# Ring depths and step schedule of a raw-Bass kNN-hypergraph kernel: key, transpose and threshold buffers resized, with releases, scatters, gathers, widenings and projection drains moved to other steps

A Trainium2 kernel in raw Bass, reviewed for correctness before it was run.

## The reference

~~~python
import numpy as np
import jax
import jax.numpy as jnp
def _softmax(x, axis=-1):
    return jax.nn.softmax(x, axis=axis)
def _gelu(x):
    return jax.nn.gelu(x, approximate=True)
def _silu(x):
    return jax.nn.silu(x)
def _sigmoid(x):
    return jax.nn.sigmoid(x)
def _layernorm(x, axis=-1, eps=1e-05):
    m = jnp.mean(x, axis=axis, keepdims=True)
    v = jnp.var(x, axis=axis, keepdims=True)
    return (x - m) / jnp.sqrt(v + eps)
def _scatter_add(tgt, idx, src, axis=0):
    return tgt.at[idx].add(src)
def _segment_sum(src, seg, n):
    return jax.ops.segment_sum(src, seg, n)
kernel_name = 'mk_conv_preact_d1_conv_nchw256_r2_ec796a'
def setup_inputs(seed: int=0):
    np.random.seed(seed)
    _w = jnp.asarray
    def _rec_inputs():
        import jax
        import jax.numpy as jnp
        _gk = jax.random.key(seed)
        x = -0.0002928 + 1 * jax.random.normal(jax.random.fold_in(_gk, 1), (4, 128, 32, 32), jnp.float32)
        return x
    x = _rec_inputs()
    def _L0_conv_setup():
        import jax, jax.numpy as jnp
        import numpy as np
        THRESHOLD = 10.0
        K = 24
        EPS = 1e-09
        BN_EPS = 1e-05
        key = jax.random.key(seed)
        k0, k1, k2, k3 = jax.random.split(key, 4)
        B, C, H, W = (4, 128, 32, 32)
        x = jax.random.normal(k0, (B, C, H, W), jnp.float32)
        fc_w = jax.random.normal(k1, (C, C), jnp.float32) * (1.0 / np.sqrt(C))
        fc_b = jax.random.normal(k2, (C,), jnp.float32) * 0.01
        dist_w = jax.random.normal(k3, (32, C), jnp.float32) * (1.0 / np.sqrt(C))
        bn_gamma = jnp.ones((C,), jnp.float32)
        bn_beta = jnp.zeros((C,), jnp.float32)
        return {'x': x, 'fc_w': fc_w, 'fc_b': fc_b, 'dist_w': dist_w, 'bn_gamma': bn_gamma, 'bn_beta': bn_beta}
    _L0_conv_all = _L0_conv_setup()
    _L0_conv_in = {k: v for k, v in _L0_conv_all.items() if k in ('fc_w', 'fc_b', 'dist_w', 'bn_gamma', 'bn_beta')}
    del _L0_conv_all
    return {'x': x, 'L0_conv_fc_w': _L0_conv_in['fc_w'], 'L0_conv_fc_b': _L0_conv_in['fc_b'], 'L0_conv_dist_w': _L0_conv_in['dist_w'], 'L0_conv_bn_gamma': _L0_conv_in['bn_gamma'], 'L0_conv_bn_beta': _L0_conv_in['bn_beta']}
def reference(x, L0_conv_fc_w, L0_conv_fc_b, L0_conv_dist_w, L0_conv_bn_gamma, L0_conv_bn_beta):
    import jax
    import jax.numpy as jnp
    def _L0_conv_ref(x, fc_w, fc_b, dist_w, bn_gamma, bn_beta):
        import jax, jax.numpy as jnp
        import numpy as np
        THRESHOLD = 10.0
        K = 24
        EPS = 1e-09
        BN_EPS = 1e-05
        B, C, H, W = x.shape
        N = H * W
        x_flat = x.reshape(B, C, N).transpose(0, 2, 1)
        emb = jnp.einsum('bnc,ec->bne', x_flat, dist_w)
        sq = jnp.sum(emb * emb, axis=-1)
        d2 = sq[:, :, None] + sq[:, None, :] - 2.0 * jnp.einsum('bne,bme->bnm', emb, emb)
        dist = jnp.sqrt(jnp.clip(d2, 0.0))
        _, idx = jax.lax.top_k(-dist, K)
        bi = jnp.arange(B)[:, None, None]
        ni = jnp.arange(N)[None, :, None]
        knn_mask = jnp.zeros((B, N, N), bool).at[bi, ni, idx].set(True)
        adj = knn_mask & (dist <= THRESHOLD)
        adj = adj | jnp.eye(N, dtype=bool)[None]
        adj_f = adj.astype(x.dtype)
        X_lin = x_flat @ fc_w.T + fc_b
        Dv = jnp.clip(jnp.sum(adj_f, axis=2), EPS, None)
        De = jnp.clip(jnp.sum(adj_f, axis=1), EPS, None)
        H_De_inv = adj_f / De[:, None, :]
        S = H_De_inv @ adj_f.transpose(0, 2, 1) / Dv[:, :, None]
        out_flat = S @ X_lin + x_flat
        out = out_flat.transpose(0, 2, 1).reshape(B, C, H, W)
        mean = jnp.mean(out, axis=(0, 2, 3))
        var = jnp.var(out, axis=(0, 2, 3))
        o = (out - mean[None, :, None, None]) * jax.lax.rsqrt(var[None, :, None, None] + BN_EPS)
        o = o * bn_gamma[None, :, None, None] + bn_beta[None, :, None, None]
        return o * jax.nn.sigmoid(o)
    def _gn(v, G=32, eps=1e-05):
        B_, C_, H_, W_ = v.shape
        g = v.reshape(B_, G, C_ // G, H_, W_)
        m = jnp.mean(g, axis=(2, 3, 4), keepdims=True)
        s = jnp.var(g, axis=(2, 3, 4), keepdims=True)
        return ((g - m) / jnp.sqrt(s + eps)).reshape(v.shape)
    def _ln_c(v, eps=1e-06):
        m = jnp.mean(v, axis=1, keepdims=True)
        s = jnp.var(v, axis=1, keepdims=True)
        return (v - m) / jnp.sqrt(s + eps)
    def _ln_t(v, eps=1e-05):
        m = jnp.mean(v, axis=-1, keepdims=True)
        s = jnp.var(v, axis=-1, keepdims=True)
        return (v - m) / jnp.sqrt(s + eps)
    def _to_tokens(v):
        B_, C_, H_, W_ = v.shape
        return v.reshape(B_, C_, H_ * W_).transpose(0, 2, 1)
    def _from_tokens(t, like):
        B_, C_, H_, W_ = like.shape
        return t.transpose(0, 2, 1).reshape(B_, C_, H_, W_)
    x = x + _L0_conv_ref(_gn(x), L0_conv_fc_w, L0_conv_fc_b, L0_conv_dist_w, L0_conv_bn_gamma, L0_conv_bn_beta)
    return x
_drawn_inputs = setup_inputs
def setup_inputs(seed=0):
    import zlib
    import numpy as np
    out = dict(_drawn_inputs(seed))
    spreads = {'L0_conv_bn_gamma': (1.0, 0.2), 'L0_conv_bn_beta': (0.0, 0.1)}
    factors = {}
    for name, (base, spread) in spreads.items():
        noise = np.random.default_rng([zlib.crc32(name.encode()), seed]).standard_normal(out[name].shape)
        drawn = base * np.exp(spread * noise) if base else spread * noise
        out[name] = jnp.asarray(drawn.astype(out[name].dtype))
    for name, factor in factors.items():
        out[name] = (out[name] * factor).astype(out[name].dtype)
    return out
~~~

## The kernel before

This version passed the check below.

Parts that the change does not touch are left out, as marked.

~~~python
from contextlib import ExitStack
import concourse.bass as bass
from concourse import mybir
from concourse.alu_op_type import AluOpType as ALU
import numpy as np
ACT = mybir.ActivationFunctionType
AX = mybir.AxisListType
F32 = mybir.dt.float32
BF16 = mybir.dt.bfloat16
F32R = mybir.dt.float32r
I32 = mybir.dt.int32
P = 128
B, C, N, E = 4, 128, 1024, 32
TILES = N // P
ALL = B * TILES
HALF = N // 2
TH = TILES // 2
PIECES = 3
T_PIECES = 2
NEAREST = 24
CHUNK = 64
CHUNKS = N // CHUNK
GROUP = 4
GN_EPS, BN_EPS, DEG_EPS = 1e-5, 1e-5, 1e-9
assert GN_EPS == BN_EPS
KEYS = 8
HS = TILES
THRS = 4
FLAGS = 4
XBUFS = 3
AHEAD = 4
SCALE_STEP = 3
EMB_STEPS = {1: 1, 5: 2, 10: 3}
X_MIDDLE = {0: (0, 0), 1: (0, 1), 4: (1, 0), 5: (1, 1), 10: (2, 0), 12: (2, 1), 20: (3, 0), 21: (3, 1)}
X_LOW = {0: (0, 0), 1: (0, 1), 4: (1, 0), 5: (1, 1), 11: (2, 0), 13: (2, 1), 20: (3, 0), 21: (3, 1)}
WIDEN_STEPS = {6: (0, 1), 7: (2, 3), 8: (4, 5), 10: (6,), 11: (7,)}
X_STEPS = {0: [(0, 0), (0, 1)], 3: [(1, 0)], 4: [(1, 1)], 8: [(2, 0)], 9: [(2, 1)], 18: [(3, 0), (3, 1)]}
T_BLOCKS = HALF // (C + 1)
T_BANKS = -(-TILES // T_BLOCKS)
ROWS = E + 2
SECOND = P // 2
LAST_IN = -float(np.nextafter(np.float32(100), np.float32(200))) / 2
FIRST_OUT = -float(np.nextafter(np.float32(-2 * LAST_IN), np.float32(200))) / 2
UNDER = 2 * P - 0.5
UNDER_LAST = P - 0.5
UNDER_BITS = int(np.float32(UNDER).view(np.int32))
UNDER_LAST_BITS = int(np.float32(UNDER_LAST).view(np.int32))
STEEP = 2.0 ** 80
KEY_SCALE = float(np.nextafter(np.float32(1), np.float32(0))) * STEEP
SELF_NOISE = 2.0 ** -11
SELF_MOST = 49.0
LOWEST = -3.0e38
HIGHEST = -1.0e-20
C_GROUP, C_IDENT, C_SQ, C_LR = 0, P, 2 * P, 3 * P
C_ONE = C_LR + 4
C_END = C_ONE + 1
# ... lines 57 to 70 left out
def build(nc, x, fc_wT, fc_b, dist_wide, gamma, beta, const, norm_rows, inv_rows, out):
    ctx = ExitStack()
    with ctx:
        def sb(name, shape, dt=F32):
            return ctx.enter_context(nc.sbuf_tensor(name, shape, dt))
        def ps(name, shape, dt=F32):
            return ctx.enter_context(nc.psum_tensor(name, shape, dt))
        def sem(name):
            return ctx.enter_context(nc.semaphore(name))
# ... lines 80 to 107 left out
        xp = sb("xp", [P, XBUFS, TILES, PIECES * C + 1], BF16)
        key = sb("key", [P, KEYS, N])
        cand = sb("cand", [P, 2, CHUNKS, 8])
        cwork = sb("cwork", [P, 2, CHUNKS * 8 + 8])
        top = sb("top", [P, THRS, 3, 8])
        bound = sb("bound", [P, THRS])
        marks = sb("marks", [P, THRS], BF16)
        one_b = sb("one_b", [P, 1], BF16)
        most = sb("most", [P, 1])
        least = sb("least", [P, 1])
        work = sb("work", [P, N])
        H = sb("H", [P, HS, N], BF16)
        HT = sb("HT", [P, TILES, TILES, P], BF16)
        wide = sb("wide", [P, 2, TILES, HALF], F32R)
        cs = sb("cs", [P, B, TILES])
        rdv = sb("rdv", [P, B, TILES])
        rde = sb("rde", [P, TILES])
        t32 = sb("t32", [P, N])
        tp = sb("tp", [P, T_PIECES, N], F32R)
        dvb = sb("dvb", [P, 2, N])
        prod = sb("prod", [P, 2, HALF])
        bn_st = sb("bn_st", [P, B * 2 + 1, 6])
        bn_mv = sb("bn_mv", [P, 2])
        centre = sb("centre", [P, 2])
        bn_s = sb("bn_s", [P, 4])
        pg = ps("pg", [P, 2, HALF])
        pt = ps("pt", [P, T_BANKS, HALF])
        po = ps("po", [P, 2, HALF])
        misc = ps("misc", [P, HALF])
        names = ("const_in d_in w_in x_in0 x_in1 x_in23 out_done setup ones_cols gstat gmean gdm gvar gsd gscale "
                 "xn0_ready xn_ready filled drained po_filled po_drained e_sq n_filled l_made r_made norm_out "
                 "x_hi x_res x_mid "
                 "x_lo limited signed marked flagged flag_read noise_made key_used h_ready h_used t_scaled t_hi "
                 "t_lo widened widened_last gvar_in bn_var rdv_ready rdv_out dvb_in spread dvb_made o_ready o_used y_ready step slow_step stats_done bn_sd "
                 "bn_affine silu_done summed filler_set").split()
        s = {n: sem("s_" + n) for n in names}
        norm_in = [sem(f"s_norm_in{b}") for b in range(B)]
        ht_in = [sem(f"s_ht_in{t}") for t in range(TILES)]
        def x_cols(b, t, q, wide=C):
            at = q * C + (q > 0)
            return xp[:, b % XBUFS, t, at:at + wide]
        T_GROUPS = [[(0, 3), (3, 1)], [(4, 2), (6, 2)]]
        def flag_at(g):
            row = g % FLAGS * (P // FLAGS)
            return misc[row:row + 1, 0:1]
        def least_at(g):
            row = g % FLAGS * (P // FLAGS)
            return least[row:row + 1, 0:1]
        g_sums = [misc, misc, pt[:, 0, :]]
        block = ctx.enter_context(nc.Block())
        first_pairs = [("key", 0, t) for t in range(AHEAD)]
        def pairs_of_step(b, t):
            got = []
            k = b * TILES + t + AHEAD
            if k < ALL:
                got.append(("key", k // TILES, k % TILES))
            if (B - 1, 0) in X_STEPS.get(b * TILES + t, []):
                got.append(("x", B - 1, 0))
            return got
        pair = {f: p for p, f in enumerate(first_pairs + [f for b in range(B) for t in range(TILES)
                                                           for f in pairs_of_step(b, t)])}
        po_pair = {("emb", 0): 0, ("x", 0): 1, ("emb", 1): 2, ("x", 1): 3, ("emb", 2): 4, ("x", 2): 5, ("emb", 3): 6}
        def x_bank(b, h):
            return (po if ("x", b) in po_pair else pg)[:, h, :]
        GATHER = {(b, t): (b - 1, n) for b in range(1, B)
                  for t, n in ((4, 8), (5, 8), (6, 8), (7, 8))[:3 if b == B - 1 else 4]}
        GATHER.update({(B - 1, 4): (B - 2, 12), (B - 1, 5): (B - 2, 12)})
        GROUPS = [(a, a + 1) for a in range(0, ALL - 6, 2)] + [(a,) for a in range(ALL - 6, ALL)]
        LEAD = {g[0]: i for i, g in enumerate(GROUPS)}
        TAIL_OF = {g[-1]: i for i, g in enumerate(GROUPS)}
        RELEASE = {k: [] for k in range(ALL + 1)}
        RELEASE.update({g[1] + 2: [g] for g in GROUPS if len(g) == 2})
        RELEASE.update({ALL - 4: [(ALL - 6,)], ALL - 3: [(ALL - 5,)], ALL - 2: [(ALL - 4,)],
                        ALL - 1: [(ALL - 3,), (ALL - 2,)], ALL: [(ALL - 1,)]})
        SCATTER = {k: [] for k in range(ALL)}
        for a in range(0, ALL - 6, 2):
            SCATTER[a + 4] += [a]
            SCATTER[a + 4 if (a + 2) % TILES == 0 else a + 5] += [a + 1]
        SCATTER[ALL - 3] += [ALL - 6]
        SCATTER[ALL - 2] += [ALL - 5]
        SCATTER[ALL - 1] += [ALL - 4]
        WIDEN = {k: [] for k in range(ALL)}
        for b in range(B):
            for t, tiles in WIDEN_STEPS.items():
                if b * TILES + t < ALL:
                    WIDEN[b * TILES + t] += [b * TILES + i for i in tiles]
        WIDEN[ALL - 1] += [ALL - 4, ALL - 3]
        def parts(b):
            return [(0, HALF), (HALF, 3 * HALF // 2), (3 * HALF // 2, N)] if b == B - 1 else [(0, HALF), (HALF, N)]
        def out_bank(b, i):
            a, z = parts(b)[i]
            return (pt if b == B - 1 else po)[:, i, 0:z - a]
        SILUS = [(b, a, z) for b in range(B) for a, z in ([(0, HALF), (HALF, N)] if b == 0 else
                                                          parts(b) if b == B - 1 else [(0, N)])]
        SUMS = [(b, a, z) for b in range(B) for a, z in parts(b)]
        def silus_before(b, z):
            return 1 + [sb == b and sa < z <= sz for sb, sa, sz in SILUS].index(True)
        @block.sync
        def _(sp):
            sp.dma_start(x_sb[:, 0, 0:HALF], x[0, :, 0:HALF]).then_inc(s["x_in0"], 16)
            sp.dma_start(cst[:, :], const).then_inc(s["const_in"], 16)
            sp.wait_ge(s["x_in0"], 32)
            sp.dma_start(x_sb[:, 1, :], x[1]).then_inc(s["x_in1"], 16)
            sp.dma_start(x_sb[:, 2:B, :], x[2:B].rearrange("b c n -> c b n")).then_inc(s["x_in23"], 16)
            def norms_out(b):
                sp.wait_ge(s["r_made"], b + 1)
                sp.dma_start(norm_rows[b, :].rearrange("(h n) -> h n", h=2),
                             right[E:SECOND + E + 1:SECOND, b % 2, :]).then_inc(s["norm_out"], 16)
            def norms_in(b):
                sp.wait_ge(s["norm_out"], 16 * (b + 1))
                sp.dma_start(nsq[:, b, :], norm_rows[b, :].rearrange("(t p) -> p t", p=P),
                             allow_slow_non_contiguous=True).then_inc(norm_in[b], 16)
            def inverse_out(b):
                sp.wait_ge(s["rdv_ready"], b + 1)
                sp.dma_start(inv_rows[b, :].rearrange("(t p) -> p t", p=P), rdv[:, b, :],
                             allow_slow_non_contiguous=True).then_inc(s["rdv_out"], 16)
            def inverse_in(b):
                if b > 1:
                    sp.wait_ge(s["o_used"], 2 * (b - 1))
                sp.wait_ge(s["rdv_out"], 16 * (b + 1))
                sp.dma_start(dvb[:, b % 2, :], inv_rows[b:b + 1, :].to_broadcast([P, N])).then_inc(s["dvb_in"], 16)
            def transpose(b, t):
                k = b * TILES + t
                if b > 0:
                    sp.wait_ge(s["widened"], k - TILES + 1)
                sp.wait_ge(s["h_ready"], k + 1)
                sp.dma_start_transpose(HT[:, t, :, :], H[:, k % HS, :]).then_inc(ht_in[t], 16)
            norms_out(0)
            norms_in(0)
            norms_out(1)
            norms_in(1)
            for b in range(B):
                for t in range(TILES):
                    transpose(b, t)
                    if b > 0 and t == 0:
                        inverse_in(b - 1)
                    for step, image in EMB_STEPS.items():
                        if image > 1 and b * TILES + t == step - 1:
                            norms_out(image)
                        if image > 1 and b * TILES + t == step:
                            norms_in(image)
                    if t == TILES - 1 and b < B - 1:
                        inverse_out(b)
            for i, (b, a, z) in enumerate(SUMS):
                sp.wait_ge(s["summed"], i + 1)
                sp.dma_start(out[b, :, a:z], y[:, b, a:z]).then_inc(s["out_done"], 16)
            sp.wait_ge(s["out_done"], 16 * len(SUMS))
        @block.tensor
        def _(pe):
# ... lines 257 to 271 left out
            def embed(b):
                pe.wait_ge(s["d_in"], 16)
                if b > 0:
                    pe.wait_ge(s["xn_ready"], b)
                else:
                    pe.wait_ge(s["xn0_ready"], 2)
                for h in range(2):
# ... lines 279 to 284 left out
            def norms(b):
                pe.wait_ge(s["e_sq"], b + 1)
                for h in range(2):
# ... lines 288 to 292 left out
                    mm.then_inc(s["n_filled"], 1)
            def fill_x(b, h):
                if b == 0:
                    pe.wait_ge(s["w_in"], 16 * 4)
                if ("x", b) in po_pair:
                    po_free(("x", b), h)
                else:
                    bank_free(pair["x", b, 0], h)
                for i in range(TH):
                    n = h * HALF + i * P
                    mm = pe.matmul(x_bank(b, h)[:, i * C:(i + 1) * C], xn[:, b, n:n + P], wT[:, :], start=True, stop=True,
                                   skip_group_check=True)
                mm.then_inc(s["po_filled" if ("x", b) in po_pair else "filled"], 1)
            def fill_key(b, t):
                p = pair["key", b, t]
# ... lines 308 to 316 left out
            def flag(k):
                pe.wait_ge(s["marked"], k + 1)
                if k in LEAD and LEAD[k] >= FLAGS:
                    pe.wait_ge(s["flag_read"], LEAD[k] - FLAGS + 1)
                g = LEAD[k] if k in LEAD else LEAD[k - 1]
                pe.matmul(flag_at(g), marks[:, k % THRS:k % THRS + 1], one_b[:, :], start=k in LEAD,
                          stop=k in TAIL_OF, skip_group_check=True).then_inc(s["flagged"], 1)
            def scatter(k):
# ... lines 325 to 333 left out
                for j in range(TILES):
                    lhs = H[:, k % HS, j * P:(j + 1) * P]
                    at = j % T_BLOCKS * (C + 1)
                    for q in range(PIECES):
                        wide = C + 1 if q == 0 else C
                        mm = pe.matmul(pt[:, j // T_BLOCKS, at:at + wide], lhs, x_cols(b, t, q, wide),
                                       start=(t == 0 and j % T_BLOCKS == 0 and q == 0),
                                       stop=(t == TILES - 1 and q == PIECES - 1), skip_group_check=True)
                mm.then_inc(s["h_used"], 1)
            gathered = [0] * B
            def gather(b, n):
                for i in range(gathered[b], gathered[b] + n):
                    part, q, j = i // (T_PIECES * TILES), i // TILES % T_PIECES, i % TILES
                    a, z = parts(b)[part]
                    h = a // HALF
                    if i == 0 and b == 0:
                        for hh in range(2):
                            pe.wait_ge(s["po_drained"], 2 * po_pair["emb", B - 1] + hh + 1)
                    if q == 0 and j == 0:
                        if 0 < b < B - 1:
                            pe.wait_ge(s["o_used"], 2 * (b - 1) + part + 1)
                        pe.wait_ge(s["widened"], min(b * TILES + z // P, ALL - 1))
                        if b == B - 1 and z == N:
                            pe.wait_ge(s["widened_last"], 2)
                    if part == 0 and j % TH == 0:
                        pe.wait_ge(s[("t_hi", "t_lo")[q]], 2 * b + j // TH + 1)
                    mm = pe.matmul(out_bank(b, part), tp[:, q, j * C:(j + 1) * C], wide[:, h, j, a - h * HALF:z - h * HALF],
                                   start=(j == 0 and q == 0), stop=(j == TILES - 1 and q == T_PIECES - 1),
                                   skip_group_check=True)
                    if q == T_PIECES - 1 and j == TILES - 1:
                        mm.then_inc(s["o_ready"], 1)
                gathered[b] += n
            def spread_inverse(b):
                pe.wait_ge(s["rdv_ready"], b + 1)
                for h in range(2):
                    pe.wait_ge(s["drained"], 2 * (len(pair) - 1) + h + 1)
                    for i in range(TH):
                        t = h * TH + i
                        mm = pe.matmul(pg[:, h, i * P:(i + 1) * P], rdv[:, b, t:t + 1].to_broadcast([P, P]), ident,
                                       start=True, stop=True, skip_group_check=True)
# ... lines 374 to 394 left out
            for h in range(2):
                fill_x(0, h)
            group_means(2, 2, B)
            keep_busy(3)
            for b in range(B):
                for t in range(TILES):
                    k = b * TILES + t
                    if k + AHEAD < ALL:
                        fill_key((k + AHEAD) // TILES, (k + AHEAD) % TILES)
                    early = k >= ALL - 3
                    if early:
                        flag(k - 1)
                    for kk in SCATTER[k]:
                        scatter(kk)
                    if k in EMB_STEPS:
                        embed(EMB_STEPS[k])
                    if k - 1 in EMB_STEPS:
                        norms(EMB_STEPS[k - 1])
                    for bb, h in X_STEPS.get(k, []):
                        if bb > 0:
                            fill_x(bb, h)
                    if k == 1:
                        group_variances(2, 2, B)
                    if (b, t) in GATHER:
                        gather(*GATHER[b, t])
                    if k > 0 and not early:
                        flag(k - 1)
                    if k < 4:
                        keep_busy(3)
            flag(ALL - 1)
            scatter(ALL - 3)
            scatter(ALL - 2)
            scatter(ALL - 1)
            spread_inverse(B - 1)
            gather(B - 1, len(parts(B - 1)) * T_PIECES * TILES)
        @block.scalar
        def _(act):
# ... lines 432 to 468 left out
            def drain_x(b, h):
                cols = slice(h * HALF, (h + 1) * HALF)
                if ("x", b) in po_pair:
                    act.wait_ge(s["po_filled"], 2 * po_pair["x", b] + h + 1)
                else:
                    act.wait_ge(s["filled"], 2 * pair["x", b, 0] + h + 1)
                if b > 0:
                    act.wait_ge(s["x_lo"], 2 * (b - 1) + h + 1)
                if b >= XBUFS:
                    act.wait_ge(s["h_used"], TILES * (b - XBUFS + 1))
                act.activation(x32[:, cols], x_bank(b, h), ACT.Copy).then_inc(s["x_hi"], 1)
                act.wait_ge(s["x_hi"], 4 * b + 2 * h + 1)
                act.sem_inc(s["po_drained" if ("x", b) in po_pair else "drained"], 1)
                act.activation(x_cols(b, slice(h * TH, (h + 1) * TH), 0),
                               x32[:, cols].rearrange("p (t c) -> p t c", c=C), ACT.Copy).then_inc(s["x_hi"], 1)
            def drain_key(b, t):
                p = pair["key", b, t]
                k = b * TILES + t
                for h, cols in halves():
                    act.wait_ge(s["filled"], 2 * p + h + 1)
                    if h == 0 and k >= KEYS:
                        act.wait_ge(s["key_used"], k - KEYS + 1)
                    act.activation(key[:, k % KEYS, cols], pg[:, h, :], ACT.Copy).then_inc(s["drained"], 1)
            def adjacency(k):
                b, t = divmod(k, TILES)
                act.wait_ge(s["limited"], k + 1)
                if k >= HS:
                    act.wait_ge(s["h_used"], k - HS + 1)
                    act.wait_ge(ht_in[k % HS], 16 * (k // HS))
                act.activation(H[:, k % HS, :], key[:, k % KEYS, :], ACT.Sigmoid, scale=KEY_SCALE,
                               bias=bound[:, k % THRS:k % THRS + 1], accum_out=cs[:, b, t:t + 1]).then_inc(s["signed"], 1)
            def mark(k):
                b, t = divmod(k, TILES)
                act.wait_ge(s["signed"], k + 1)
                if k == 0:
                    act.wait_ge(s["setup"], 5)
                if k >= THRS:
                    act.wait_ge(s["flagged"], k - THRS + 1)
                act.activation(marks[:, k % THRS:k % THRS + 1], cs[:, b, t:t + 1], ACT.Sigmoid, scale=-STEEP,
                               bias=most[:, :]).then_inc(s["marked"], 1)
            def t_high(b):
                if b > 0:
                    act.wait_ge(s["o_ready"], 2 * b)
                for h, cols in halves():
                    act.wait_ge(s["t_scaled"], 2 * b + h + 1)
                    act.activation(tp[:, 0, cols], t32[:, cols], ACT.Copy).then_inc(s["t_hi"], 1)
            def widen_last():
                act.wait_ge(ht_in[TILES - 1], 16 * B)
                act.activation(wide[:, 1, TH:TILES, HALF - P:HALF], HT[:, TILES - 1, TH:TILES, :], ACT.Copy)\
                    .then_inc(s["widened_last"], 1)
            def spread_copy(b):
                for h, cols in halves():
                    act.wait_ge(s["spread"], h + 1)
                    act.activation(dvb[:, b % 2, cols], pg[:, h, :], ACT.Copy).then_inc(s["dvb_made"], 1)
            group_sd(0, 0, 1)
            squares(0)
            first_operands()
            drain_key(0, 0)
            group_sd(1, 1, 2)
            drain_key(0, 1)
            drain_key(0, 2)
            act.activation(warm[:, :], eps_col[:, :], ACT.Sigmoid)
            drain_key(0, 3)
            for b in range(B):
                for t in range(TILES):
                    k = b * TILES + t
                    if k > 0:
                        adjacency(k - 1)
                        mark(k - 1)
                    if k - 2 in EMB_STEPS:
                        operands(EMB_STEPS[k - 2], 1)
                    if b > 0 and t == SCALE_STEP + 1:
                        t_high(b - 1)
                    if k + AHEAD < ALL:
                        drain_key((k + AHEAD) // TILES, (k + AHEAD) % TILES)
                    if k in EMB_STEPS:
                        squares(EMB_STEPS[k])
                    if k - 1 in EMB_STEPS:
                        operands(EMB_STEPS[k - 1], 0)
                    for bb, h in X_STEPS.get(k, []):
                        drain_x(bb, h)
            adjacency(ALL - 1)
            mark(ALL - 1)
            t_high(B - 1)
            widen_last()
            spread_copy(B - 1)
            act.activation(warm[:, :], eps_col[:, :], ACT.Silu)
            act.wait_ge(s["bn_affine"], 2)
            for b, a, z in SILUS:
                act.activation(y[:, b, a:z], y[:, b, a:z], ACT.Silu, scale=bn_s[:, 2:3],
                               bias=bn_s[:, 3:4]).then_inc(s["silu_done"], 1)
        @block.gpsimd
        def _(pool):
# ... lines 562 to 572 left out
            def x_piece(b, h, q):
                return x_cols(b, slice(h * TH, (h + 1) * TH), q)
            def x_middle(b, h):
                pool.wait_ge(s["x_hi"], 4 * b + 2 * h + 2)
# ... lines 577 to 579 left out
                pool.tensor_copy(x_piece(b, h, 1), x_tiles(xr32, h)).then_inc(s["x_mid"], 1)
            def x_low(b, h):
                pool.wait_ge(s["x_mid"], 2 * b + h + 1)
                pool.tensor_tensor(x_piece(b, h, 2), x_tiles(xr32, h), x_piece(b, h, 1), ALU.subtract)\
                    .then_inc(s["x_lo"], 1)
            def t_low(b):
                for h, cols in halves():
                    pool.wait_ge(s["t_hi"], 2 * b + h + 1)
                    pool.tensor_tensor(tp[:, 1, cols], t32[:, cols], tp[:, 0, cols].bitcast(F32), ALU.subtract)\
                        .then_inc(s["t_lo"], 1)
            def widen(k):
                b, t = divmod(k, TILES)
                pool.wait_ge(ht_in[t], 16 * (b + 1))
                if b > 0 and t % TH == 0:
                    pool.wait_ge(s["o_ready"], 2 * (b - 1) + t // TH + 1)
                pool.tensor_copy(wide[:, t // TH, :, t % TH * P:(t % TH + 1) * P], HT[:, t, :, :]).then_inc(s["widened"], 1)
            def widen_last():
                pool.wait_ge(ht_in[TILES - 1], 16 * B)
                pool.tensor_copy(wide[:, 1, 0:TH, HALF - P:HALF], HT[:, TILES - 1, 0:TH, :]).then_inc(s["widened_last"], 1)
            def residual(b, h):
                pool.wait_ge(s["o_used"], 2 * b + h + 1)
                pool.tensor_tensor(y[:, b, h * HALF:(h + 1) * HALF], prod[:, h, :], xn[:, b, h * HALF:(h + 1) * HALF],
                                   ALU.add).then_inc(s["y_ready"], 1)
            def group_inverse():
                pool.wait_ge(s["gvar_in"], 1)
                pool.wait_ge(s["setup"], 2)
                pool.tensor_tensor(gn_rs[:, 2:B], gn_sd[:, 2:B], minus_half[:, :], ALU.pow).then_inc(s["gscale"], 1)
            def self_noise(b):
                pool.wait_ge(norm_in[b], 16)
                if b > 0:
                    pool.wait_ge(s["noise_made"], 3 * b)
# ... lines 611 to 622 left out
            for b in range(B):
                for t in range(TILES):
                    k = b * TILES + t
                    if k in X_MIDDLE:
                        x_middle(*X_MIDDLE[k])
                    if k in X_LOW:
                        x_low(*X_LOW[k])
                    if k == 3:
                        group_inverse()
                        pool.wait_ge(s["gscale"], 3)
                        pool.wait_ge(s["x_in23"], 16)
                        normalise(2)
                    if k == 7:
                        normalise(3)
                    if t == TILES - 2 and b + 1 < B:
                        self_noise(b + 1)
                    if b > 0 and t == SCALE_STEP + 1:
                        t_low(b - 1)
                    for kk in WIDEN[k]:
                        widen(kk)
                    if b > 1 and t in (5, 6):
                        residual(b - 2, t - 5)
            widen(ALL - 2)
            for h in range(2):
                residual(B - 2, h)
            widen_last()
            pool.wait_ge(s["bn_var"], 1)
            pool.tensor_tensor(bn_s[:, 1:2], bn_s[:, 0:1], minus_half[:, 0:1], ALU.pow).then_inc(s["bn_sd"], 1)
        @block.vector
        def _(dve):
            chain = [0]
            def signal(ins):
                chain[0] += 1
                ins.then_inc(s["step"], 1)
                return chain[0]
            def link(ins):
                dve.wait_ge(s["step"], signal(ins))
            def group_stats(a, z):
                for b in range(a, z):
# ... lines 662 to 668 left out
            def group_scale(k, a, z):
                dve.wait_ge(s["gmean"], k + 1)
                moved = signal(dve.tensor_tensor(gn_dm[:, a:z], gn_mv[:, a:z, 0], g_sums[k][:, 0:z - a], ALU.subtract))
                signal(dve.tensor_scalar(gn_nm[:, a:z], g_sums[k][:, 0:z - a], -1.0, None, ALU.mult))
                dve.wait_ge(s["step"], moved)
                for b in range(a, z):
                    ins = dve.scalar_tensor_tensor(gn_q[:, b:b + 1], gn_dm[:, b:b + 1], gn_dm[:, b:b + 1],
# ... lines 676 to 680 left out
            def candidates(k, chunks):
                if 0 in chunks:
                    dve.wait_ge(s["drained"], 2 * pair["key", k // TILES, k % TILES] + (1 if k == 0 else 2))
                for c in chunks:
                    if k == 0 and c == CHUNKS // 2:
                        dve.wait_ge(s["drained"], 2 * pair["key", 0, 0] + 2)
                    ins = dve.max(cand[:, k % 2, c, :], key[:, k % KEYS, c * CHUNK:(c + 1) * CHUNK])
                if CHUNKS - 1 in chunks:
                    signal(ins)
            def search(k):
                def ahead(first, end):
                    if k + 1 < ALL:
                        candidates(k + 1, range(first, end))
                src = cand[:, k % 2, :, :].rearrange("p c e -> p (c e)")
                if k == 0:
                    dve.wait_ge(s["setup"], 4)
                dve.wait_ge(s["step"], chain[0])
                for r in range(2):
                    found = signal(dve.max(top[:, k % THRS, r, :], src))
                    ahead(4 * r, 4 * r + 2)
                    dve.wait_ge(s["step"], found)
                    replaced = signal(dve.match_replace(cwork[:, r, 0:CHUNKS * 8], top[:, k % THRS, r, :], src, 2 * FIRST_OUT))
                    ahead(4 * r + 2, 4 * r + 4)
                    dve.wait_ge(s["step"], replaced)
                    src = cwork[:, r, 0:CHUNKS * 8]
                found = signal(dve.max(top[:, k % THRS, 2, :], cwork[:, 1, :]))
                ahead(8, 10)
                dve.wait_ge(s["step"], found)
                limit(k)
                for g in RELEASE[k]:
                    read_flag(g)
                ahead(10, CHUNKS)
            def limit(k):
                b, t = divmod(k, TILES)
                if t == 0:
                    dve.wait_ge(s["noise_made"], 3 * (b + 1))
                if k >= THRS:
                    dve.wait_ge(s["signed"], k - THRS + 1)
                dve.tensor_scalar(bound[:, k % THRS:k % THRS + 1], top[:, k % THRS, 2, 7:8], noise[:, b, t:t + 1], -STEEP,
                                  ALU.min, ALU.mult).then_inc(s["limited"], 1)
            def read_flag(g):
# ... lines 722 to 724 left out
            def release(g):
                i = LEAD[g[0]]
                dve.wait_ge(s["flag_read"], i + 1)
                under = dve.value_load(least_at(i).bitcast(I32))
                with dve.If(under < (UNDER_BITS if len(g) == 2 else UNDER_LAST_BITS)):
                    for k in g:
                        pick(k)
                with dve.Else():
                    dve.nop()
                dve.sem_inc(s["h_ready"], len(g))
                dve.sem_inc(s["key_used"], len(g))
            def pick(k):
                b, t = divmod(k, TILES)
                keyc = key[:, k % KEYS, :]
                steps = [0]
                def then(ins):
# ... lines 741 to 745 left out
                for r in range(3):
                    then(dve.max(top[:, k % THRS, r, :], src))
                    then(dve.match_replace(work[:, :], top[:, k % THRS, r, :], src, FIRST_OUT))
                    src = work[:, :]
                then(dve.tensor_tensor(H[:, k % HS, :], keyc, work[:, :], ALU.is_gt))
                blk = H[:, k % HS, t * P:(t + 1) * P]
                then(dve.tensor_tensor(blk, blk, ident_b[:, :], ALU.max))
                then(dve.tensor_reduce(cs[:, b, t:t + 1], H[:, k % HS, :], AX.X, ALU.add))
                dve.sem_clear(s["slow_step"])
            def scale_t(b):
# ... lines 756 to 781 left out
            def out_part(b, i):
# ... lines 783 to 786 left out
                if b < B - 1:
                    dve.wait_ge(s["dvb_in"], 16 * (b + 1))
                else:
                    dve.wait_ge(s["dvb_made"], a // HALF + 1)
                dve.tensor_tensor(prod[:, a // HALF, a % HALF:a % HALF + z - a],
# ... lines 792 to 797 left out
            dve.wait_ge(s["x_in0"], 32)
            dve.wait_ge(s["step"], group_stats(0, 1))
            group_moments(0, 1)
            group_scale(0, 0, 1)
# ... lines 802 to 806 left out
            dve.wait_ge(s["x_in1"], 16)
            dve.wait_ge(s["step"], group_stats(1, 2))
            group_moments(1, 2)
            dve.wait_ge(s["n_filled"], 1)
# ... lines 811 to 816 left out
            group_inverse(1, 1, 2)
            dve.wait_ge(s["step"], group_stats(3, B))
            group_moments(2, B)
            for b in range(B):
                for t in range(TILES):
                    k = b * TILES + t
                    search(k)
                    if k == 0:
                        group_scale(2, 2, B)
                    if k == 2:
                        dve.wait_ge(s["gvar"], 3)
                        dve.tensor_scalar(gn_sd[:, 2:B], g_sums[2][:, B:B + 2], GN_EPS, None, ALU.add).then_inc(s["gvar_in"], 1)
                    for g in RELEASE[k]:
                        release(g)
                    if b > 0 and t == SCALE_STEP - 1:
                        invert_dv(b - 1)
                    if b > 1 and t == 2:
                        out_part(b - 2, 0)
                    if b > 1 and t == 3:
                        out_part(b - 2, 1)
                    if b > 0 and t == SCALE_STEP:
                        scale_t(b - 1)
            for g in RELEASE[ALL]:
                read_flag(g)
                release(g)
            invert_dv(B - 1)
            out_part(B - 2, 0)
            scale_t(B - 1)
            split_last_t(B - 1)
            out_part(B - 2, 1)
            for b in range(B - 1):
                for h in range(2):
                    y_stats(b, h)
# ... lines 850 to 870 left out
def kernel(x, L0_conv_fc_w, L0_conv_fc_b, L0_conv_dist_w, L0_conv_bn_gamma, L0_conv_bn_beta):
# ... lines 872 to 886 left out
    args = [nc.dram_tensor(k, a.shape, mybir.dt.from_np(a.dtype), kind="ExternalInput").ap()
            for k, a in arrays.items()]
    out = nc.dram_tensor("out", (B, C, N), F32, kind="ExternalOutput").ap()
    norm_rows = nc.dram_tensor("norm_rows", (B, N), F32, kind="Internal").ap()
    inv_rows = nc.dram_tensor("inv_rows", (B, N), F32, kind="Internal").ap()
# ... lines 892 to 895 left out
~~~

## The change

The change gives the engines more slack between a tile's search and its release. Key tiles and threshold slots get deeper rings (10 and 8). Most flag pairs are released one step later, and scatters, embeddings, scaling, gathers and widenings move with them. The transposed-adjacency buffer shrinks from one slot per tile to a five-slot ring to help pay for the keys, and its semaphores and waits are re-indexed by `k % HTS`. Projection drains on the scalar engine get their own table so that those of x1 and x2 run a step after the fills.

~~~diff
--- before.py
+++ after.py
@@ -22,20 +22,24 @@
 CHUNKS = N // CHUNK
 GROUP = 4
 GN_EPS, BN_EPS, DEG_EPS = 1e-5, 1e-5, 1e-9
 assert GN_EPS == BN_EPS
-KEYS = 8
+KEYS = 10
 HS = TILES
-THRS = 4
+HTS = 5
+NEAR = 18
+THRS = 8
 FLAGS = 4
 XBUFS = 3
 AHEAD = 4
-SCALE_STEP = 3
-EMB_STEPS = {1: 1, 5: 2, 10: 3}
-X_MIDDLE = {0: (0, 0), 1: (0, 1), 4: (1, 0), 5: (1, 1), 10: (2, 0), 12: (2, 1), 20: (3, 0), 21: (3, 1)}
-X_LOW = {0: (0, 0), 1: (0, 1), 4: (1, 0), 5: (1, 1), 11: (2, 0), 13: (2, 1), 20: (3, 0), 21: (3, 1)}
-WIDEN_STEPS = {6: (0, 1), 7: (2, 3), 8: (4, 5), 10: (6,), 11: (7,)}
-X_STEPS = {0: [(0, 0), (0, 1)], 3: [(1, 0)], 4: [(1, 1)], 8: [(2, 0)], 9: [(2, 1)], 18: [(3, 0), (3, 1)]}
+SCALE_STEPS = {1: 4, 2: 4, 3: 3}
+EMB_STEPS = {1: 1, 6: 2, 11: 3}
+X_MIDDLE = {0: (0, 0), 1: (0, 1), 5: (1, 0), 6: (1, 1), 10: (2, 0), 13: (2, 1), 20: (3, 0), 21: (3, 1)}
+X_LOW = {0: (0, 0), 1: (0, 1), 5: (1, 0), 6: (1, 1), 11: (2, 0), 14: (2, 1), 20: (3, 0), 21: (3, 1)}
+WIDEN_STEPS = [{7: (0, 1), 8: (2, 3), 9: (4, 5), 11: (6,), 12: (7,)}] * 2 +\
+    [{7: (0, 1), 8: (2, 3), 9: (4, 5), 10: (6,), 11: (7,)}, {6: (0, 1), 7: (2, 3)}]
+X_STEPS = {3: [(1, 0)], 4: [(1, 1)], 8: [(2, 0)], 9: [(2, 1)], 18: [(3, 0), (3, 1)]}
+X_DRAINS = {0: [(0, 0), (0, 1)], 4: [(1, 0)], 5: [(1, 1)], 9: [(2, 0)], 10: [(2, 1)], 18: [(3, 0), (3, 1)]}
 T_BLOCKS = HALF // (C + 1)
 T_BANKS = -(-TILES // T_BLOCKS)
 ROWS = E + 2
 SECOND = P // 2
@@ -116,9 +120,9 @@
         most = sb("most", [P, 1])
         least = sb("least", [P, 1])
         work = sb("work", [P, N])
         H = sb("H", [P, HS, N], BF16)
-        HT = sb("HT", [P, TILES, TILES, P], BF16)
+        HT = sb("HT", [P, HTS, TILES, P], BF16)
         wide = sb("wide", [P, 2, TILES, HALF], F32R)
         cs = sb("cs", [P, B, TILES])
         rdv = sb("rdv", [P, B, TILES])
         rde = sb("rde", [P, TILES])
@@ -141,9 +145,9 @@
                  "t_lo widened widened_last gvar_in bn_var rdv_ready rdv_out dvb_in spread dvb_made o_ready o_used y_ready step slow_step stats_done bn_sd "
                  "bn_affine silu_done summed filler_set").split()
         s = {n: sem("s_" + n) for n in names}
         norm_in = [sem(f"s_norm_in{b}") for b in range(B)]
-        ht_in = [sem(f"s_ht_in{t}") for t in range(TILES)]
+        ht_in = [sem(f"s_ht_in{i}") for i in range(HTS)]
         def x_cols(b, t, q, wide=C):
             at = q * C + (q > 0)
             return xp[:, b % XBUFS, t, at:at + wide]
         T_GROUPS = [[(0, 3), (3, 1)], [(4, 2), (6, 2)]]
@@ -168,30 +172,34 @@
                                                            for f in pairs_of_step(b, t)])}
         po_pair = {("emb", 0): 0, ("x", 0): 1, ("emb", 1): 2, ("x", 1): 3, ("emb", 2): 4, ("x", 2): 5, ("emb", 3): 6}
         def x_bank(b, h):
             return (po if ("x", b) in po_pair else pg)[:, h, :]
-        GATHER = {(b, t): (b - 1, n) for b in range(1, B)
-                  for t, n in ((4, 8), (5, 8), (6, 8), (7, 8))[:3 if b == B - 1 else 4]}
-        GATHER.update({(B - 1, 4): (B - 2, 12), (B - 1, 5): (B - 2, 12)})
+        GATHER = {(b, t): (b - 1, 8) for b in range(1, B - 1) for t in (5, 6, 7)}
+        GATHER.update({(b + 1, 0): (b - 1, 8) for b in range(1, B - 1)})
+        GATHER.update({(B - 1, 4): (B - 2, 12), (B - 1, 5): (B - 2, 12), (B - 1, 6): (B - 2, 8)})
         GROUPS = [(a, a + 1) for a in range(0, ALL - 6, 2)] + [(a,) for a in range(ALL - 6, ALL)]
         LEAD = {g[0]: i for i, g in enumerate(GROUPS)}
         TAIL_OF = {g[-1]: i for i, g in enumerate(GROUPS)}
         RELEASE = {k: [] for k in range(ALL + 1)}
-        RELEASE.update({g[1] + 2: [g] for g in GROUPS if len(g) == 2})
-        RELEASE.update({ALL - 4: [(ALL - 6,)], ALL - 3: [(ALL - 5,)], ALL - 2: [(ALL - 4,)],
-                        ALL - 1: [(ALL - 3,), (ALL - 2,)], ALL: [(ALL - 1,)]})
+        for g in GROUPS[:-6]:
+            RELEASE[g[1] + (2 if g[0] >= NEAR else 3)] += [g]
+        RELEASE[ALL - 4] += [(ALL - 6,)]
+        RELEASE[ALL - 3] += [(ALL - 5,)]
+        RELEASE[ALL - 2] += [(ALL - 4,)]
+        RELEASE[ALL - 1] += [(ALL - 3,), (ALL - 2,)]
+        RELEASE[ALL] += [(ALL - 1,)]
         SCATTER = {k: [] for k in range(ALL)}
         for a in range(0, ALL - 6, 2):
-            SCATTER[a + 4] += [a]
-            SCATTER[a + 4 if (a + 2) % TILES == 0 else a + 5] += [a + 1]
+            step = a + (4 if a >= NEAR else 5)
+            SCATTER[step] += [a]
+            SCATTER[step if (a + 2) % TILES == 0 else step + 1] += [a + 1]
         SCATTER[ALL - 3] += [ALL - 6]
         SCATTER[ALL - 2] += [ALL - 5]
         SCATTER[ALL - 1] += [ALL - 4]
         WIDEN = {k: [] for k in range(ALL)}
         for b in range(B):
-            for t, tiles in WIDEN_STEPS.items():
-                if b * TILES + t < ALL:
-                    WIDEN[b * TILES + t] += [b * TILES + i for i in tiles]
+            for t, tiles in WIDEN_STEPS[b].items():
+                WIDEN[b * TILES + t] += [b * TILES + i for i in tiles]
         WIDEN[ALL - 1] += [ALL - 4, ALL - 3]
         def parts(b):
             return [(0, HALF), (HALF, 3 * HALF // 2), (3 * HALF // 2, N)] if b == B - 1 else [(0, HALF), (HALF, N)]
         def out_bank(b, i):
@@ -227,12 +235,12 @@
                 sp.wait_ge(s["rdv_out"], 16 * (b + 1))
                 sp.dma_start(dvb[:, b % 2, :], inv_rows[b:b + 1, :].to_broadcast([P, N])).then_inc(s["dvb_in"], 16)
             def transpose(b, t):
                 k = b * TILES + t
-                if b > 0:
-                    sp.wait_ge(s["widened"], k - TILES + 1)
+                if k >= HTS:
+                    sp.wait_ge(s["widened"], k - HTS + 1)
                 sp.wait_ge(s["h_ready"], k + 1)
-                sp.dma_start_transpose(HT[:, t, :, :], H[:, k % HS, :]).then_inc(ht_in[t], 16)
+                sp.dma_start_transpose(HT[:, k % HTS, :, :], H[:, k % HS, :]).then_inc(ht_in[k % HTS], 16)
             norms_out(0)
             norms_in(0)
             norms_out(1)
             norms_in(1)
@@ -410,10 +418,9 @@
                         embed(EMB_STEPS[k])
                     if k - 1 in EMB_STEPS:
                         norms(EMB_STEPS[k - 1])
                     for bb, h in X_STEPS.get(k, []):
-                        if bb > 0:
-                            fill_x(bb, h)
+                        fill_x(bb, h)
                     if k == 1:
                         group_variances(2, 2, B)
                     if (b, t) in GATHER:
                         gather(*GATHER[b, t])
@@ -493,9 +500,9 @@
                 b, t = divmod(k, TILES)
                 act.wait_ge(s["limited"], k + 1)
                 if k >= HS:
                     act.wait_ge(s["h_used"], k - HS + 1)
-                    act.wait_ge(ht_in[k % HS], 16 * (k // HS))
+                    act.wait_ge(ht_in[(k - HS) % HTS], 16 * ((k - HS) // HTS + 1))
                 act.activation(H[:, k % HS, :], key[:, k % KEYS, :], ACT.Sigmoid, scale=KEY_SCALE,
                                bias=bound[:, k % THRS:k % THRS + 1], accum_out=cs[:, b, t:t + 1]).then_inc(s["signed"], 1)
             def mark(k):
                 b, t = divmod(k, TILES)
@@ -512,10 +519,10 @@
                 for h, cols in halves():
                     act.wait_ge(s["t_scaled"], 2 * b + h + 1)
                     act.activation(tp[:, 0, cols], t32[:, cols], ACT.Copy).then_inc(s["t_hi"], 1)
             def widen_last():
-                act.wait_ge(ht_in[TILES - 1], 16 * B)
-                act.activation(wide[:, 1, TH:TILES, HALF - P:HALF], HT[:, TILES - 1, TH:TILES, :], ACT.Copy)\
+                act.wait_ge(ht_in[(ALL - 1) % HTS], 16 * ((ALL - 1) // HTS + 1))
+                act.activation(wide[:, 1, TH:TILES, HALF - P:HALF], HT[:, (ALL - 1) % HTS, TH:TILES, :], ACT.Copy)\
                     .then_inc(s["widened_last"], 1)
             def spread_copy(b):
                 for h, cols in halves():
                     act.wait_ge(s["spread"], h + 1)
@@ -536,17 +543,17 @@
                         adjacency(k - 1)
                         mark(k - 1)
                     if k - 2 in EMB_STEPS:
                         operands(EMB_STEPS[k - 2], 1)
-                    if b > 0 and t == SCALE_STEP + 1:
+                    if b > 0 and t == SCALE_STEPS[b] + 1:
                         t_high(b - 1)
                     if k + AHEAD < ALL:
                         drain_key((k + AHEAD) // TILES, (k + AHEAD) % TILES)
                     if k in EMB_STEPS:
                         squares(EMB_STEPS[k])
                     if k - 1 in EMB_STEPS:
                         operands(EMB_STEPS[k - 1], 0)
-                    for bb, h in X_STEPS.get(k, []):
+                    for bb, h in X_DRAINS.get(k, []):
                         drain_x(bb, h)
             adjacency(ALL - 1)
             mark(ALL - 1)
             t_high(B - 1)
@@ -588,15 +595,15 @@
                     pool.tensor_tensor(tp[:, 1, cols], t32[:, cols], tp[:, 0, cols].bitcast(F32), ALU.subtract)\
                         .then_inc(s["t_lo"], 1)
             def widen(k):
                 b, t = divmod(k, TILES)
-                pool.wait_ge(ht_in[t], 16 * (b + 1))
+                pool.wait_ge(ht_in[k % HTS], 16 * (k // HTS + 1))
                 if b > 0 and t % TH == 0:
                     pool.wait_ge(s["o_ready"], 2 * (b - 1) + t // TH + 1)
-                pool.tensor_copy(wide[:, t // TH, :, t % TH * P:(t % TH + 1) * P], HT[:, t, :, :]).then_inc(s["widened"], 1)
+                pool.tensor_copy(wide[:, t // TH, :, t % TH * P:(t % TH + 1) * P], HT[:, k % HTS, :, :]).then_inc(s["widened"], 1)
             def widen_last():
-                pool.wait_ge(ht_in[TILES - 1], 16 * B)
-                pool.tensor_copy(wide[:, 1, 0:TH, HALF - P:HALF], HT[:, TILES - 1, 0:TH, :]).then_inc(s["widened_last"], 1)
+                pool.wait_ge(ht_in[(ALL - 1) % HTS], 16 * ((ALL - 1) // HTS + 1))
+                pool.tensor_copy(wide[:, 1, 0:TH, HALF - P:HALF], HT[:, (ALL - 1) % HTS, 0:TH, :]).then_inc(s["widened_last"], 1)
             def residual(b, h):
                 pool.wait_ge(s["o_used"], 2 * b + h + 1)
                 pool.tensor_tensor(y[:, b, h * HALF:(h + 1) * HALF], prod[:, h, :], xn[:, b, h * HALF:(h + 1) * HALF],
                                    ALU.add).then_inc(s["y_ready"], 1)
@@ -635,9 +642,9 @@
                     if k == 7:
                         normalise(3)
                     if t == TILES - 2 and b + 1 < B:
                         self_noise(b + 1)
-                    if b > 0 and t == SCALE_STEP + 1:
+                    if b > 0 and t == SCALE_STEPS[b] + 1:
                         t_low(b - 1)
                     for kk in WIDEN[k]:
                         widen(kk)
                     if b > 1 and t in (5, 6):
@@ -827,15 +834,15 @@
                         dve.wait_ge(s["gvar"], 3)
                         dve.tensor_scalar(gn_sd[:, 2:B], g_sums[2][:, B:B + 2], GN_EPS, None, ALU.add).then_inc(s["gvar_in"], 1)
                     for g in RELEASE[k]:
                         release(g)
-                    if b > 0 and t == SCALE_STEP - 1:
+                    if b > 0 and t == SCALE_STEPS[b] - 1:
                         invert_dv(b - 1)
                     if b > 1 and t == 2:
                         out_part(b - 2, 0)
                     if b > 1 and t == 3:
                         out_part(b - 2, 1)
-                    if b > 0 and t == SCALE_STEP:
+                    if b > 0 and t == SCALE_STEPS[b]:
                         scale_t(b - 1)
             for g in RELEASE[ALL]:
                 read_flag(g)
                 release(g)
~~~

## The check

The check is the build for the chip, then a run in the instruction-level simulator with its race detector on. The run must end, and the outputs must be finite and agree with the reference within bounds. The ways it can end:

A. it passes
B. a data race: two accesses to the same memory (SBUF, PSUM or DRAM) that nothing orders, a PSUM bank conflict among them
C. a semaphore race: a wait that different increments can meet, or an increment or clear that is not ordered with a wait and can change what the wait sees
D. deadlock or hang: instructions wait on each other for ever, whether the build finds the cycle, the simulator stops, or the run times out
E. NaN or inf turns up in an output or on the way
F. wrong values: finite, but they differ from the reference by more than the check allows
G. a read of memory that was never written or still holds another tile's data, or an access out of bounds
H. the build refuses the kernel: no space, an operand or instruction that the hardware rules do not allow, or a check of the builder such as low-precision accumulation
I. the chip stops the program with an error

## The review, before the run

Numbers are the global step k, 0 to 31. "Pool 7" means step 7 of the Pool loop.

**HT ring (largest new risk).** `transpose` writes slot `k % HTS` after `sp.wait_ge(s["widened"], k - HTS + 1)`, so `widen(k-5)` has read the slot. `WIDEN` lists tiles in ascending order, so the count names the right tile.
- Slot 1 receives k = 1, 6, 11, 16, 21, 26, 31. That is seven transposes, or 112, which matches `16 * ((ALL - 1) // HTS + 1)`.
- `adjacency(k)` waits for transpose k-8 with matching slot and count.
- A later transpose on the same semaphore may be in flight during that wait. It was issued only after Pool had waited for the earlier one, so no other increment can satisfy the wait.

**Deadlock through the in-order SP queue.**
- T5 needs widen(0) at Pool 7, and widen(5) is at Pool 9.
- T13 needs widen(8) at Pool 15, and widen(13) is at Pool 17.
- T21 needs widen(16) at Pool 23, and widen(21) is at Pool 25.
- T29 needs widen(24) at Pool 30, and widen(29) is at Pool 31. T31 needs widen(26) at Pool 31, before `widen_last`.
- widen(8) and widen(12) need `o_ready` 1 and 2, from PE 14 and 16. They run at Pool 15 and 17.
- widen(16) and (20) need PE 22 and 24, and run at Pool 23 and 25. widen(24) and (28) need PE 29 and 30, and run at Pool 30 and 31.
- `norms_in(2)` now follows T6 (DVE 10) and is needed at Pool 14. `norms_in(3)` follows T11 (DVE 14) and is needed at Pool 22.
- `inverse_out(0)` waits for DVE 11, and T8 would wait until DVE 12 anyway.

Every wait points to earlier work.

**Release, keys, H.** Pairs release at a+4, or a+3 from 18 on. The order stays monotone: (16,17) at 20, (18,19) at 21, (24,25) at 27, then singles from 28.
- Scatter follows one step later, in order. `SCATTER[22]` is [17, 18] and `SCATTER[29]` is [25, 26].
- `drain_key(j+4)` needs keys up to j-6, released by DVE j-2 at the latest.
- `adjacency(k)` at ACT k+1 needs scatter(k-8), at PE k-3 or earlier.
- Flag slots: the read of group i at about 2i+4 precedes its reuse at 2i+9, guarded by `flag_read`.
- `bound` and `marks` use `THRS` in both index and wait.

**po banks.** Fill order is emb0, x0, emb1 (PE 1), x1 (3, 4), emb2 (6), x2 (8, 9), emb3 (11), gather (13). ACT drains in the same order: x1 at 4 and 5, emb2 at 7 and 8, x2 at 9 and 10, emb3 at 12 and 13. This agrees with `po_pair`. x0 is filled before the loop, so removing key 0 from `X_STEPS` loses nothing. x3 remains in pg at 18 in both tables, so `pair` is unchanged.

**Projection pieces.** `x_middle(1,*)` at Pool 5 and 6 follows ACT 4 and 5. x2 runs at Pool 10 and 13 after ACT 9 and 10. The low pieces precede scatter(8), (16) and (24) at PE 13, 21 and 28.

**Scale and gather.** Scatters 7, 15 and 23 end at PE 11, 19 and 26; `scale_t` runs at DVE 12, 20 and 27.
- The high and low splits run at 13, 21 and 28, where gathering starts.
- Gather counts are 8·4, 8·4 and 12+12+8, so 32 each.
- `out_part` at DVE 18, 19, 26 and 27 follows PE 14, 16, 22 and 24. The gathers' `o_used` waits are met by those steps.
- `invert_dv` at 11, 19 and 26 follows the batch's last release at 10, 18 and 25.

**Space.** Keys add 8 KiB, HT gives back 6 KiB, and `top`, `bound` and `marks` add about 0.4 KiB, for a net of about 2.4 KiB per partition. The visible buffers sum to about 147 KiB. With the unseen x, normalised and operand buffers the total comes near the 208 KiB that the Trainium skill's SBUF page gives as usable. PSUM stays at 8 banks.

**Numerics.** No arithmetic or dtype changed.

Least trusted: the SBUF total, because part of the allocation list is not shown. Next is the five-slot transpose ring behind the in-order SP queue, which closes on paper at every trip.

A 0.84, B 0.03, C 0.02, D 0.04, E 0.005, F 0.015, G 0.01, H 0.035, I 0.005

Forecast: A.

## The result

The version passed the check. It also gave the right result on a Trainium2 chip.

## Which parts matter

Each of these was run through the same check:

- the change without its part at lines 414 to 517 (from `if bb > 0:`) of the kernel before: was refused by the build ("IndexError: list index out of range /   line 900, in kernel: build(nc, *args, norm_rows, inv_rows, out) /   line 438, in build: @block.scalar")

## Why

**The transposed-adjacency ring.** `transpose` writes slot `k % HTS` after `sp.wait_ge(s["widened"], k - HTS + 1)`. Pool's `WIDEN` lists name tiles in ascending order, so that count means `widen(k - 5)` has finished reading the slot. With the old guard (`if b > 0`, distance `TILES`), transpose 5 would have had no wait and could have overwritten slot 0 before `widen(0)` read it (not run).

**The transpose semaphores.** The five semaphores are shared by tiles five apart, so every index and target had to move together. Slot 1 receives k = 1, 6, 11, 16, 21, 26 and 31. That is seven transposes, and `16 * ((ALL - 1) // HTS + 1)` is 112. A later transpose cannot satisfy an earlier wait early, because it is issued only after Pool has waited for the earlier one in full.

**What the left-out part decides.** Without lines 414 to 517 the build stopped with "IndexError: list index out of range" in the scalar block. The old `ht_in[k % HS]` reaches 5 at tile 13, which the scalar loop handles at k = 14, and the list now has five entries. The old `ht_in[TILES - 1]` in the scalar `widen_last` would fail too, but it stands later. Had the list kept eight entries, `adjacency(13)` would have waited on a semaphore that nothing increments (not run).

The same part also removes `if bb > 0:`. With `X_STEPS` no longer holding step 0, that guard would always be true, so it cannot be the cause.

**The in-order queues.**
- Transpose 29 needs `widen(24)` at Pool step 30, and `widen(29)` follows at step 31.
- `widen(24)` needs the fifth `o_ready`. The gathers of 12 + 12 + 8 reach their sixteenth matmul at tensor step 29.
- Those sixteen matmuls need `widened` at 20, which Pool step 24 gives.

No waiter here depends on an instruction placed after it in a queue that the waiter holds up.

**The po banks.** On the scalar engine, `squares(EMB_STEPS[k])` stands before the `drain_x` calls of the same step. `po_pair` puts `("emb", 2)` right after `("x", 1)`, and half 1 of x1 now drains at step 5. Had `EMB_STEPS` kept `5: 2`, `squares(2)` would stand first at step 5 and, if its body waits for both halves, wait for the embedding. The tensor engine would wait for the bank, and the drain that frees it would stand behind `squares(2)`, which would be a deadlock. Moving the embeddings to 6 and 11 puts them after the drains at 5 and 10. This slip was not run, and the bodies of `squares` and `po_free` are among the lines left out.

**Release and scatter.** Pairs release at a + 4, or at a + 3 from tile 18 on, and scatter starts one step later in tile order. `drain_key(j + 4)` needs keys up to j - 6, which are released by step j - 2. The counted semaphores `h_ready`, `key_used` and `h_used` therefore still stand for the tiles their waits assume.

**Not settled.** The runs do not test each wait or step move separately. The passing build shows that the buffers fit, but not by how much.

## On a chip

This version also gave the right result on a Trainium2 chip, so the simulator's verdict was confirmed there for that run. Other timings of the DMA transposes against the engines stay open. The code shown issues its transposes from SP alone, which avoids the two-stream corruption that the Trainium skill's DMA page describes.

## The review in hindsight

The forecast of a pass was right. The deciding step was counting the five-slot ring on both sides: which `widen` frees the slot and which step runs it, for the tiles traced, and how many transposes slot 1's semaphore receives. It checked `adjacency`'s new slot and count, the very wait whose old form failed the build when put back.

One real gap: "emb2 at 7 and 8" lists only the operand drains and skips `squares`, which the scalar loop calls at step 6, in a place ahead of any `drain_x` of the same step (step 6 has none). That call order is where a deadlock could have sat if the drains had moved without the embeddings and `squares` waited for both halves, and the review closed the place by comparing fill and drain order only.

The statement that the SBUF total "comes near the 208 KiB" rests on buffers it did not count. It was marked as the least trusted point, and the build accepted the allocation.

## What to carry to other kernels

When a ring is shortened, re-derive every slot index, semaphore index and wait target that used the old depth, on every engine. Here, putting the scalar engine's old indices back made the build fail. When drains move to another step, lay out each in-order engine's calls within one step and check that no wait stands ahead of the drain that would release it. Count semaphore increments per slot over the whole run and compare them with the last wait.
